# A change to a kernel

A Trainium2 kernel in raw Bass. Each change is traced through the code before it is run; then its result is given, and at the end why.

## The inputs

The reference program's inputs, by name, type and shape:

~~~text
L0_attn_query: float32 [1, 1024, 256]
L0_attn_w_q: float32 [256, 2048]
L0_attn_b_q: float32 [2048]
L0_attn_w_k: float32 [256, 2048]
L0_attn_b_k: float32 [2048]
L0_attn_w_v: float32 [256, 2048]
L0_attn_b_v: float32 [2048]
L0_attn_w_o: float32 [2048, 256]
L0_attn_b_o: float32 [256]
L0_ffn_gate_w: float32 [32, 256]
L0_ffn_gate_bias: float32 [32]
L0_ffn_w1: float32 [32, 256, 128]
L0_ffn_w2: float32 [32, 128, 256]
L0_ffn_w3: float32 [32, 256, 128]
L0_ffn_shared_gate: float32 [256, 256]
L0_ffn_shared_up: float32 [256, 256]
L0_ffn_shared_down: float32 [256, 256]
L0_c: float32 [1, 256]
L0_wmod: float32 [256, 1536]
L1_attn_Wqkv_w: float32 [4096, 256]
L1_attn_Wqkv_b: float32 [4096]
L1_attn_lambda_q1: float32 [128]
L1_attn_lambda_k1: float32 [128]
L1_attn_lambda_q2: float32 [128]
L1_attn_lambda_k2: float32 [128]
L1_attn_subln_w: float32 [256]
L1_attn_out_w: float32 [256, 2048]
L1_attn_out_b: float32 [256]
L1_ffn_gate_w: float32 [704, 256]
L1_ffn_up_w: float32 [704, 256]
L1_ffn_down_w: float32 [256, 704]
L1_ffn_gate_s: float32 [704]
L1_ffn_up_s: float32 [704]
L1_ffn_down_s: float32 [256]
L1_c: float32 [1, 256]
L1_wmod: float32 [256, 1536]
L2_attn_Wq: float32 [256, 256]
L2_attn_bq: float32 [256]
L2_attn_Wk: float32 [256, 256]
L2_attn_bk: float32 [256]
L2_attn_Wv: float32 [256, 256]
L2_attn_bv: float32 [256]
L2_attn_Wo: float32 [256, 256]
L2_attn_bo: float32 [256]
L2_ffn_w_gate: float32 [1024, 256]
L2_ffn_w_up: float32 [1024, 256]
L2_ffn_w_down: float32 [256, 1024]
L2_c: float32 [1, 256]
L2_wmod: float32 [256, 1536]
L3_attn_W_in: float32 [256, 256]
L3_attn_b_in: float32 [256]
L3_attn_W_gx: float32 [8, 32, 16]
L3_attn_b_gx: float32 [8, 16]
L3_attn_W_ga: float32 [8, 32, 16]
L3_attn_b_ga: float32 [8, 16]
L3_attn_a_real: float32 [128]
L3_attn_a_imag: float32 [128]
L3_attn_W_out: float32 [256, 256]
L3_attn_b_out: float32 [256]
L3_ffn_W_base: float32 [256, 256]
L3_ffn_b_base: float32 [256]
L3_ffn_router_W: float32 [8, 256]
L3_ffn_A: float32 [8, 16, 256]
L3_ffn_Bw: float32 [8, 256, 16]
L3_c: float32 [1, 256]
L3_wmod: float32 [256, 1536]
~~~

## The kernel

This version passes the check below. Parts that the changes do not touch are left out, as marked.

~~~python
from contextlib import ExitStack
import numpy as np
import concourse.bass as bass
from concourse import mybir
F32 = mybir.dt.float32
BF16 = mybir.dt.bfloat16
U32 = mybir.dt.uint32
I32 = mybir.dt.int32
ALU = mybir.AluOpType
ACT = mybir.ActivationFunctionType
AX_X = mybir.AxisListType.X
P = 128
TOKENS = 1024
TILES = TOKENS // P
# ... lines 15 to 34 left out
class Core:
    def __init__(self, nc, ctx):
# ... lines 37 to 58 left out
        self.stats = sb("stats", [P, TILES, 6], F32)
# ... lines 60 to 67 left out
        self.norm_sems = {key: self.sem("norm_" + key) for key in
                          ("stats", "mv", "veps", "rstd", "xn", "transposed", "ht_kept",
# ... lines 70 to 93 left out
class Norm:
# ... lines 95 to 99 left out
    def stats(self, dve, i):
        core, s = self.core, self.s
        dve.bn_stats(core.stats[:, i, :], core.x[:, i, :]).then_inc(s["stats"], 1)
        dve.wait_ge(s["stats"], self.count(i))
        dve.bn_aggr(core.mv[:, i, :], core.stats[:, i, :]).then_inc(s["mv"], 1)
        dve.wait_ge(s["mv"], self.count(i))
        dve.tensor_scalar(core.veps[:, i:i + 1], core.mv[:, i, 1:2], LN_EPS, None, ALU.add).then_inc(s["veps"], 1)
# ... lines 107 to 111 left out
    def scale(self, dve, i):
        core, s = self.core, self.s
        dve.wait_ge(s["rstd"], self.count(i))
        dve.tensor_scalar(core.xn[:, i, :], core.x[:, i, :], core.mv[:, i, 0:1], core.rstd[:, i:i + 1],
                          ALU.subtract, ALU.mult).then_inc(s["xn"], 1)
    def turn(self, pe, i, banks):
        core, s = self.core, self.s
        pe.wait_ge(s["xn"], self.count(i))
        if i >= 2:
            pe.wait_ge(s["ht_kept"], self.count(i - 2))
        for k in range(KT):
            last = pe.transpose(banks[i % 2][:, k * P:k * P + P], core.xn[:, i, k * P:k * P + P], core.ident[:])
        last.then_inc(s["transposed"], 1)
    def keep(self, act, i, banks):
# ... lines 126 to 130 left out
        for k in range(KT):
            last = act.activation(core.ht[:, k, i * P:i * P + P], banks[i % 2][:, k * P:k * P + P], ACT.Identity,
                                  scale=modc[:, 2 * self.which, k:k + 1], bias=modc[:, 2 * self.which + 1, k:k + 1])
# ... lines 134 to 171 left out
        before = 5 * self.layer
# ... lines 173 to 187 left out
def start(core, A):
    nc = core.nc
    norm = Norm(core, 0)
    mod = Modulation(core, 0, 4, 5)
    banks = [core.ps[:, b, :] for b in range(2)]
    with ExitStack() as ctx:
# ... lines 194 to 219 left out
        def _(dve):
            dve.wait_ge(core.s_x, 16)
            for i in range(TILES):
                norm.stats(dve, i)
                if i >= 1:
                    norm.scale(dve, i - 1)
# ... lines 226 to 228 left out
            norm.scale(dve, TILES - 1)
# ... lines 230 to 236 left out
        def _(pe):
            pe.wait_ge(s_const, 8)
            mod.products(pe)
            for i in range(TILES):
                norm.turn(pe, i, banks)
def causal_blocks(i):
    return i + 1
def attention_l0(core, A, norm):
    nc = core.nc
    HEADS, HD = 16, 128
    PAIRS = HEADS // 2
    STEPS = 2 * TILES
# ... lines 249 to 253 left out
    before = [sum(chunks[:s]) for s in range(STEPS + 2)]
# ... lines 255 to 260 left out
    index_of = {(b, what): n for n, b, what in GROUPS.values()}
    FIRST = ((0, "k0"), (0, "q0"), (0, "k1"), (0, "q1"), (0, "v0"), (0, "v1"), (1, "k0"))
    NG, NF = len(GROUPS), len(FIRST)
    with ExitStack() as ctx:
        w = carve(core.early, *2 * [(3 * KT * HD + 2,)])
        probs, probs_t, *qt = carve(core.arena, (2, TOKENS), (2, TILES, P), (TOKENS,), (TOKENS,))
        bias_v = core.sb("bias_v", [P, HEADS], F32, ctx)
# ... lines 268 to 272 left out
        att = core.sb("att", [P, HEADS, TOKENS], F32, ctx)
        wo = core.sb("wo", [P, HEADS, D], F32, ctx)
# ... lines 275 to 286 left out
        turned = core.sem("turned", ctx)
        turned_kept = core.sem("turned_kept", ctx)
        valued = core.sem("valued", ctx)
        att_kept = core.sem("att_kept", ctx)
# ... lines 291 to 295 left out
        T = [ps[:, 4, :], ps[:, 5, :]]
# ... lines 297 to 301 left out
        def _(sp):
# ... lines 303 to 313 left out
            sp.dma_start(w[1][:], A["l0_wqkv"][HEADS - 1]).then_inc(w_sem[1], 16)
            sp.wait_ge(att_kept, 4 * PAIRS + 1)
            core.load_arena(sp, A, 0)
        @block.tensor
        def _(pe):
# ... lines 319 to 336 left out
            def scores(p, s):
                b, i = (s // TILES) % 2, s % TILES
                pe.wait_ge(exped, STEPS * p + s - 2 + 1 + CREDIT)
                n = causal_blocks(i) * P
                for c in range(0, n, BANK):
                    e = min(n, c + BANK)
                    pe.matmul(S[s % 2][:, c:e], qt[b][:, i * P:i * P + P], kt[b][:, c:e], start=True, stop=(e < n))
                pe.matmul(S[s % 2][:, n - P:n], core.ident_bf[:], core.causal_bf[:], start=False,
                          stop=True).then_inc(scored, 1)
            def transposes(p, s):
                i = s % TILES
                pe.wait_ge(normed, STEPS * p + s + 1)
                for c in range(chunks[s]):
                    pe.wait_ge(turned_kept, PER_PAIR * p + before[s] + c - 2 + 1 + CREDIT)
                    tb = T[(before[s] + c) % 2]
# ... lines 352 to 354 left out
                    last.then_inc(turned, 1)
            def values(p, s):
                b, i = s // TILES, s % TILES
                if i % 4 == 0:
                    pe.wait_ge(att_kept, 4 * p + s // 4 + 1)
                for j in range(causal_blocks(i)):
                    if j % 4 == 0:
                        pe.wait_ge(turned_kept, PER_PAIR * p + before[s] + j // 4 + 1 + CREDIT)
                    last = pe.matmul(V[:, (i % 4) * P:(i % 4) * P + P], v[b][:, j, :], probs_t[:, s % 2, j, :],
                                     start=(j == 0), stop=(j == causal_blocks(i) - 1))
                last.then_inc(valued, 1)
            def pair(p, is_last):
                for s in range(2, STEPS + 2):
# ... lines 368 to 371 left out
                    if s < STEPS or not is_last:
                        scores(p, s)
# ... lines 374 to 386 left out
                    values(p, s - 2)
            pe.sem_inc(valued, CREDIT)
            pe.wait_ge(core.early_in, 16)
            for n, (b, what) in enumerate(FIRST):
                group(b, what, n)
                if n == 5:
                    pe.wait_ge(kept, 4)
                    scores(0, 0)
                    scores(0, 1)
# ... lines 396 to 400 left out
            pe.wait_ge(att_kept, 4 * PAIRS + 1)
            for i in range(TILES):
                if i >= 2:
                    pe.wait_ge(added, i - 1)
                for h in range(HEADS):
                    last = pe.matmul(S[i % 2][:, 0:D], att[:, h, i * P:i * P + P], wo[:, h, :],
                                     start=(h == 0), stop=(h == HEADS - 1))
                last.then_inc(outed, 1)
                if i >= 1:
                    norm.turn(pe, i - 1, T)
            norm.turn(pe, TILES - 1, T)
        @block.scalar
        def _(act):
            act.sem_inc(exped, CREDIT)
# ... lines 415 to 426 left out
            def exps(p, s):
                n = causal_blocks(s % TILES) * P
                act.wait_ge(maxed, STEPS * p + s + 1)
                if s >= 2:
                    act.wait_ge(turned, turned_by(p, s - 2))
                act.activation(probs[:, s % 2, 0:n], S[s % 2][:, 0:n], ACT.Exp, bias=nmax[:, s % 2:s % 2 + 1],
                               accum_out=rsum[:, s % 2:s % 2 + 1]).then_inc(exped, 1)
            def pair(p, is_last):
                for s in range(2, STEPS + 2 * (not is_last)):
                    exps(p, s)
# ... lines 437 to 440 left out
            for n, (b, what) in enumerate(FIRST):
                if what[0] != "q":
                    keep(b, what, n)
                if n == 5:
                    exps(0, 0)
                    exps(0, 1)
# ... lines 447 to 449 left out
            for i in range(TILES):
                norm.keep(act, i, T)
# ... lines 452 to 456 left out
        def _(dve):
            dve.sem_inc(turned_kept, CREDIT)
            dve.sem_inc(att_kept, 1)
# ... lines 460 to 467 left out
            def keep_att(p, s):
                dve.wait_ge(valued, STEPS * p + s + 1 + CREDIT)
                h, c = 2 * p + s // TILES, (s % TILES) // 4
                dve.tensor_scalar(att[:, bass.ds(h, 1), c * BANK:c * BANK + BANK].rearrange("p a t -> p (a t)"), V,
                                  bias_v[:, bass.ds(h, 1)], None, ALU.add).then_inc(att_kept, 1)
            def maxes(p, s):
                n = causal_blocks(s % TILES) * P
                dve.wait_ge(scored, STEPS * p + s + 1)
                dve.tensor_reduce(nmax[:, s % 2:s % 2 + 1], S[s % 2][:, 0:n], AX_X, ALU.max,
                                  negate=True).then_inc(maxed, 1)
            def scale_rows(p, s):
                n = causal_blocks(s % TILES) * P
                dve.wait_ge(exped, STEPS * p + s + 1 + CREDIT)
                dve.reciprocal(rinv[:, s % 2:s % 2 + 1], rsum[:, s % 2:s % 2 + 1]).then_inc(inverted, 1)
                dve.wait_ge(inverted, STEPS * p + s + 1)
                dve.tensor_scalar(probs[:, s % 2, 0:n], probs[:, s % 2, 0:n], rinv[:, s % 2:s % 2 + 1], None,
                                  ALU.mult).then_inc(normed, 1)
            def keep_turned(p, s):
                i = s % TILES
                for c in range(chunks[s]):
                    m = min(4, causal_blocks(i) - 4 * c)
                    dve.wait_ge(turned, PER_PAIR * p + before[s] + c + 1)
                    if c == 0:
                        dve.wait_ge(valued, STEPS * p + s - 2 + 1 + CREDIT)
                    dve.tensor_copy(probs_t[:, s % 2, 4 * c:4 * c + m, :],
                                    T[(before[s] + c) % 2][:, 0:m * P].rearrange("p (t d) -> p t d", t=m)
                                    ).then_inc(turned_kept, 1)
            def pair(p, is_last):
                for s in range(2, STEPS + 2):
                    if s < STEPS or not is_last:
                        maxes(p, s)
                    if s - 1 < STEPS or not is_last:
                        keep_turned(p, s - 1)
                    if s < STEPS or not is_last:
                        scale_rows(p, s)
                    if s in GROUPS and GROUPS[s][2][0] == "q" and not (is_last and s >= TILES):
                        keep_q(GROUPS[s][1], GROUPS[s][2], NG * p + NF + GROUPS[s][0])
                    if (s - 2) % 4 == 3:
                        keep_att(p, s - 2)
# ... lines 507 to 510 left out
            maxes(0, 0)
            scale_rows(0, 0)
            maxes(0, 1)
            keep_turned(0, 0)
            scale_rows(0, 1)
# ... lines 516 to 520 left out
def add_gated(dve, core, which, b, b_loaded, loaded, gated, gated_done, outs, outed, added, norm):
# ... lines 522 to 527 left out
    for i in range(TILES):
# ... lines 529 to 532 left out
        if norm is not None:
            dve.wait_ge(gated_done, 2 + i + 1)
            norm.stats(dve, i)
            norm.scale(dve, i)
EXPERTS, TOP, GROUPS_OF, TOP_GROUPS, GROUP = 32, 4, 4, 2, 8
# ... lines 538 to 559 left out
def route(core, A, slots_in, idx, wk, shared, picked, wexp, loaded):
    nc = core.nc
    x, xn, ht, ps = core.x, core.xn, core.ht, core.ps
    with ExitStack() as ctx:
# ... lines 564 to 566 left out
        scores = buf("scores", [P, TILES, EXPERTS])
# ... lines 568 to 597 left out
        step = core.sem("route_step", ctx)
# ... lines 599 to 679 left out
        def _(act):
            act.wait_ge(gated, 1)
            act.activation(scores[:].rearrange("p t e -> p (t e)"), logits, ACT.Sigmoid).then_inc(sigmoid_done, 1)
# ... lines 683 to 692 left out
        def _(dve):
            done = [0]
            def after(ins):
                ins.then_inc(step, 1)
                done[0] += 1
                dve.wait_ge(step, done[0])
# ... lines 699 to 705 left out
            after(dve.tensor_tensor(sc[:], scores[:], gbias[:].rearrange("p (a e) -> p a e", a=1).to_broadcast([P, TILES, EXPERTS]), ALU.add))
# ... lines 707 to 742 left out
            for i in range(TILES):
                last = dve.tensor_tensor(prod[:, i, :, :], hot[:, i, :, :], scores[:, i:i + 1, :].to_broadcast([P, TOP, EXPERTS]), ALU.mult)
# ... lines 745 to 768 left out
def experts(core, A, slots_in, slots_out, wexp, loaded):
# ... lines 770 to 773 left out
    with ExitStack() as ctx:
# ... lines 775 to 781 left out
        turned = core.sem("e_turned", ctx)
# ... lines 783 to 791 left out
        T = [ps[:, b, 0:D].rearrange("p (k t) -> p k t", k=KT) for b in range(2)]
# ... lines 793 to 804 left out
        def _(pe):
            pe.sem_inc(downed, CREDIT)
            pe.sem_inc(upped, CREDIT)
            def turn(g, r):
                q = RING * g + r
                pe.wait_ge(rows_loaded[r], 16 * (g + 1))
                pe.wait_ge(bt_kept, q - 2 + 1 + CREDIT)
                for k in range(KT):
                    last = pe.transpose(T[r % 2][:, k, :], rows[r][:, k * P:k * P + P], core.ident[:])
                last.then_inc(turned, 1)
# ... lines 815 to 833 left out
            def round_(g, is_last):
                for r in range(RING):
                    if r + 1 < RING:
                        turn(g, r + 1)
                    elif not is_last:
                        turn(g + 1, 0)
# ... lines 840 to 843 left out
            turn(0, 0)
# ... lines 845 to 848 left out
        def _(act):
            act.sem_inc(bt_kept, CREDIT)
            def keep_turned(g, r):
                q = RING * g + r
                act.wait_ge(turned, q + 1)
                act.wait_ge(upped, q - 2 + 1 + CREDIT)
                for k in range(KT):
                    last = act.activation(bt[r % 2][:, k, :], T[r % 2][:, k, :], ACT.Identity,
                                          scale=core.modc[:, 2, k:k + 1], bias=core.modc[:, 3, k:k + 1])
                last.then_inc(bt_kept, 1)
# ... lines 859 to 863 left out
            def round_(g, is_last):
                for r in range(RING):
                    if r + 1 < RING:
                        keep_turned(g, r + 1)
                    elif not is_last:
                        keep_turned(g + 1, 0)
# ... lines 870 to 875 left out
            keep_turned(0, 0)
# ... lines 877 to 880 left out
        def _(dve):
            dve.sem_inc(hid_done, CREDIT)
            dve.sem_inc(res_kept, CREDIT)
# ... lines 884 to 912 left out
def combine(core, slots_out, idx, wk, shared, picked, norm):
    nc = core.nc
    with ExitStack() as ctx:
        gathered = [core.sem(f"gathered{i}", ctx) for i in range(TILES // 2)]
        step = core.sem("c_step", ctx)
# ... lines 918 to 933 left out
        def _(pe):
            for i in range(TILES):
                norm.turn(pe, i, banks)
# ... lines 937 to 941 left out
        def _(dve):
            n = 0
            for i in range(TILES):
                if i % 2 == 0:
                    dve.wait_ge(gathered[i // 2], 2 * 16 * TOP)
                for k in range(TOP):
                    j = i * TOP + k
                    dve.scalar_tensor_tensor(out=shared[:, i, :], in0=picked[:, j, :], scalar=wk[:, j:j + 1],
                                             in1=shared[:, i, :], op0=ALU.mult, op1=ALU.add).then_inc(step, 1)
                    n += 1
                    dve.wait_ge(step, n)
                dve.tensor_tensor(shared[:, i, :], shared[:, i, :], core.gate[:, 1, :], ALU.mult).then_inc(step, 1)
                n += 1
                dve.wait_ge(step, n)
                dve.tensor_tensor(core.x[:, i, :], core.x[:, i, :], shared[:, i, :], ALU.add).then_inc(step, 1)
                n += 1
                dve.wait_ge(step, n)
                norm.stats(dve, i)
                if i >= LAG:
                    norm.scale(dve, i - LAG)
            for i in range(TILES - LAG, TILES):
                norm.scale(dve, i)
def attention_l1(core, A, norm):
    nc = core.nc
    GROUPS, HD, MAPS = 4, 128, 2
    VD = 2 * HD
    STEPS = 2 * TILES
# ... lines 969 to 972 left out
    LAST = STEPS + 2
    chunks = [(causal_blocks(s % TILES) + 3) // 4 for s in range(LAST + 1)]
# ... lines 975 to 988 left out
    for s in range(3, LAST + 1):
# ... lines 990 to 997 left out
    with ExitStack() as ctx:
# ... lines 999 to 1037 left out
        turned = core.sem("turned", ctx)
# ... lines 1039 to 1050 left out
        T = [ps[:, 4, :], ps[:, 5, :]]
# ... lines 1052 to 1064 left out
        def turn_bank(g, kind, t, c):
            return T[turn_no(0 if not isinstance(g, int) else g, kind, t, c) % 2]
        def active(t, is_last):
            return t < STEPS or not is_last
# ... lines 1069 to 1097 left out
        def _(pe):
# ... lines 1099 to 1119 left out
            def scores(g, s, m):
                b, i = (s // TILES) % 2, s % TILES
                pe.wait_ge(exped, MICRO * g + MAPS * (s - 1) + m + 1 + CREDIT)
                n = causal_blocks(i) * P
                for c in range(0, n, BANK):
                    e = min(n, c + BANK)
                    pe.matmul(S[m][:, c:e], q[b][m][:, i * P:i * P + P], k[m][:, c:e], start=True, stop=(e < n))
                pe.matmul(S[m][:, n - P:n], core.ident_bf[:], core.causal_bf[:], start=False,
                          stop=True).then_inc(scored, 1)
            def turn(g, t):
                pe.wait_ge(mixed_done, STEPS * g + t + 1 + CREDIT)
                for c in range(chunks[t]):
                    n = turn_no(g, "p", t, c)
                    to = turn_bank(g, "p", t, c)
                    pe.wait_ge(turned_kept, n - 2 + 1 + CREDIT)
                    for j in range(4 * c, min(4 * c + 4, causal_blocks(t % TILES))):
                        last = pe.transpose(to[:, (j % 4) * P:(j % 4) * P + P], mixed[:, t % 2, j * P:j * P + P],
                                            core.ident[:])
                    last.then_inc(turned, 1)
            def turn_out(g, t):
# ... lines 1140 to 1145 left out
                last.then_inc(turned, 1)
            def values(g, t):
                pe.wait_ge(o_kept, STEPS * g + t + 1)
                n = causal_blocks(t % TILES)
                for j in range(n):
                    if j % 4 == 0:
                        pe.wait_ge(turned_kept, turn_no(g, "p", t, j // 4) + 1 + CREDIT)
                    last = pe.matmul(O, mixed_t[:, t % 2, j, :], v[:, j, :], start=(j == 0), stop=(j == n - 1))
                last.then_inc(valued, 1)
            def kv_group(g, is_last):
                for s in range(3, LAST + 1):
# ... lines 1157 to 1164 left out
                    if active(s, is_last):
                        for m in range(MAPS):
                            scores(g, s, m)
                    if active(s - 1, is_last):
                        turn(g, s - 1)
# ... lines 1170 to 1184 left out
                    if active(s - 2, is_last):
                        values(g, s - 2)
# ... lines 1187 to 1189 left out
            pe.sem_inc(valued, CREDIT)
            pe.sem_inc(turned, 2)
            for n, what in enumerate(FIRST):
# ... lines 1193 to 1195 left out
                if n == 4:
                    pe.wait_ge(kept, 4)
                    for m in range(MAPS):
                        scores(0, 0, m)
            for s in (1, 2):
                for m in range(MAPS):
                    scores(0, s, m)
                turn(0, s - 1)
            pe.wait_ge(kept, NF - 1)
            values(0, 0)
# ... lines 1206 to 1210 left out
            for i in range(TILES):
# ... lines 1212 to 1217 left out
                if i >= 1:
                    norm.turn(pe, i - 1, T)
            norm.turn(pe, TILES - 1, T)
        @block.scalar
        def _(act):
            act.sem_inc(exped, CREDIT)
            act.sem_inc(o_kept, 1)
# ... lines 1225 to 1234 left out
            def exps(g, s, m):
                n = causal_blocks(s % TILES) * P
                act.wait_ge(maxed, MICRO * g + MAPS * s + m + 1)
                act.wait_ge(mixed_done, STEPS * g + s - 2 + 1 + CREDIT)
                act.activation(ex[:, s % 2, m, 0:n], S[m][:, 0:n], ACT.Exp, bias=nmax[:, s % 2, m:m + 1],
                               accum_out=rsum[:, s % 2, m:m + 1]).then_inc(exped, 1)
            def keep_o(g, t):
# ... lines 1242 to 1245 left out
                act.activation(osq[:, t % 2, :], o[:, t % 2, :], ACT.Square, scale=float(VD) ** -0.5,
                               accum_out=ssq[:, t % 2:t % 2 + 1]).then_inc(squared, 1)
            def kv_group(g, is_last):
                for s in range(3, LAST + 1):
                    if active(s, is_last):
                        for m in range(MAPS):
                            exps(g, s, m)
# ... lines 1253 to 1255 left out
                    if active(s - 2, is_last):
# ... lines 1257 to 1262 left out
            for s in range(3):
                for m in range(MAPS):
                    exps(0, s, m)
# ... lines 1266 to 1269 left out
            for i in range(TILES):
                norm.keep(act, i, T)
# ... lines 1272 to 1289 left out
        def _(dve):
            dve.sem_inc(turned_kept, CREDIT + 2)
            dve.sem_inc(mixed_done, CREDIT)
            dve.sem_inc(on_done, CREDIT)
            dve.wait_ge(lam_loaded, 32)
            for j in range(2):
                dve.tensor_tensor_reduce(out=lam_rows[:, 2 * j, :], in0=lam_rows[:, 2 * j, :], in1=lam_rows[:, 2 * j + 1, :],
                                         scale=1.0, scalar=0.0, op0=ALU.mult, op1=ALU.add,
# ... lines 1298 to 1317 left out
            def maxes(g, s):
                n = causal_blocks(s % TILES) * P
                for m in range(MAPS):
                    dve.wait_ge(scored, MICRO * g + MAPS * s + m + 1)
                    dve.tensor_reduce(nmax[:, s % 2, m:m + 1], S[m][:, 0:n], AX_X, ALU.max,
                                      negate=True).then_inc(maxed, 1)
            def turned_by(g, kind, t):
                return turn_no(g, kind, t, chunks[t] - 1 if kind == "p" else 0) + 1
            def mix(g, s):
# ... lines 1327 to 1336 left out
                if s >= 2:
                    dve.wait_ge(turned, turned_by(g, "p", s - 2))
                dve.scalar_tensor_tensor(out=mixed[:, b, 0:n], in0=ex[:, b, 0, 0:n], scalar=rinv[:, b, 0:1],
                                         in1=ex[:, b, 1, 0:n], op0=ALU.mult, op1=ALU.add).then_inc(mixed_done, 1)
            def keep_turned(g, t):
                for c in range(chunks[t]):
                    m = min(4, causal_blocks(t % TILES) - 4 * c)
                    dve.wait_ge(turned, turn_no(g, "p", t, c) + 1)
                    if c == 0:
                        dve.wait_ge(valued, STEPS * g + t - 2 + 1 + CREDIT)
                    dve.tensor_copy(mixed_t[:, t % 2, 4 * c:4 * c + m, :],
                                    turn_bank(g, "p", t, c)[:, 0:m * P].rearrange("p (t d) -> p t d", t=m)
                                    ).then_inc(turned_kept, 1)
            def scale_rows(g, t):
                dve.wait_ge(rms_done, STEPS * g + t + 1)
                dve.wait_ge(turned, turned_by(g, "o", t - 2))
                dve.tensor_scalar(on[:, t % 2, :], o[:, t % 2, :], rms[:, t % 2:t % 2 + 1], None,
                                  ALU.mult).then_inc(on_done, 1)
            def keep_out(g, t):
                dve.wait_ge(turned, turn_no(g, "o", t, 0) + 1)
# ... lines 1357 to 1361 left out
            def kv_group(g, is_last):
                for s in range(3, LAST + 1):
                    if active(s, is_last):
                        maxes(g, s)
                    scale_rows(g, s - 3)
                    if active(s - 1, is_last):
                        keep_turned(g, s - 1)
                    if active(s, is_last):
# ... lines 1370 to 1377 left out
            for s in range(3):
                maxes(0, s)
                if s > 0:
                    keep_turned(0, s - 1)
# ... lines 1382 to 1387 left out
def swiglu(core, A, hidden, scaled, run, units_before, norm):
# ... lines 1389 to 1394 left out
    with ExitStack() as ctx:
# ... lines 1396 to 1412 left out
        def _(pe):
# ... lines 1414 to 1423 left out
            def down(c):
                pe.wait_ge(s["hid_done"], units_before + NF * (c + 1))
                for j in range(4):
# ... lines 1427 to 1434 left out
                    if c == 1:
                        for t in ((0, 1), (2, 3), (4,), (5, 6))[j]:
                            norm.turn(pe, t, turn_banks)
# ... lines 1438 to 1444 left out
            norm.turn(pe, TILES - 1, turn_banks)
        @block.scalar
        def _(act):
# ... lines 1448 to 1450 left out
            for n, (c, f) in enumerate(UNITS):
# ... lines 1452 to 1455 left out
                act.activation(sil[0:m, n % 2, :], ps[0:m, 2 * (n % 2), :], ACT.Silu,
                               scale=scales[0:m, 0, f:f + 1] if scaled else 1.0).then_inc(s["silued"], 1)
# ... lines 1458 to 1464 left out
        def _(dve):
# ... lines 1466 to 1485 left out
            def add(c):
                for j in range(4):
# ... lines 1488 to 1493 left out
                    norm.stats(dve, i)
                    if c == 1:
                        norm.scale(dve, i)
# ... lines 1497 to 1500 left out
            for i in range(4):
                norm.scale(dve, i)
            add(1)
def ffn_l1(core, A, norm):
    swiglu(core, A, 704, True, 0, 0, norm)
def ffn_l2(core, A, norm):
    swiglu(core, A, 1024, False, 1, 2 * len(range(0, 704, P)), norm)
def attention_l2(core, A, norm):
    nc = core.nc
    HEADS, HD = 4, 64
    STEPS = 2 * HEADS
    ROUNDS = TILES // 2
    SCALE = 0.5
    x, ht, ps = core.x, core.ht, core.ps
    with ExitStack() as ctx:
        w, bias = carve(core.early, (3, KT, D), (3, KT))
        wo = core.sb("wo", [P, KT, D], F32, ctx)
        bo = core.sb("bo", [P, D], F32, ctx)
        qt = core.sb("qt", [P, KT, TOKENS], F32, ctx)
        kt = core.sb("kt", [P, KT, TOKENS], F32, ctx)
        v = core.sb("v", [P, TILES, D], F32, ctx)
        qc = core.sb("qc", [P, 2, KT, P], F32, ctx)
        probs = core.sb("probs", [P, 2, TOKENS], F32, ctx)
        probs_t = core.sb("probs_t", [P, 2, TILES, P], F32, ctx)
        nmax = core.sb("nmax", [P, 2], F32, ctx)
        rsum = core.sb("rsum", [P, 2], F32, ctx)
        rinv = core.sb("rinv", [P, 2], F32, ctx)
        att = core.sb("att", [P, 2, KT, P], F32, ctx)
        gated = core.sb("gated", [P, 2, D], F32, ctx)
        wo_loaded = core.sem("wo_loaded", ctx)
        projected = core.sem("projected", ctx)
        kept = core.sem("kept", ctx)
        q_copied = core.sem("q_copied", ctx)
        scored = core.sem("scored", ctx)
        maxed = core.sem("maxed", ctx)
        exped = core.sem("exped", ctx)
        inverted = core.sem("inverted", ctx)
        normed = core.sem("normed", ctx)
        turned = core.sem("turned", ctx)
        turned_kept = core.sem("turned_kept", ctx)
        valued = core.sem("valued", ctx)
        att_kept = core.sem("att_kept", ctx)
        outed = core.sem("outed", ctx)
# ... lines 1544 to 1550 stand in the diff
        O = ps[:, 7, 0:D]
        GROUPS = [(part, m, c) for m in range(KT) for c in range(CHUNKS) for part in (0, 1)] + [(2, c, 0) for c in range(4)]
        block = ctx.enter_context(nc.Block(no_gpsimd_drain=True))
        @block.sync
        def _(sp):
            sp.dma_start(wo[:], A["l2_wo"]).then_inc(wo_loaded, 16)
            sp.dma_start(bo[:], A["l2_bo"].to_broadcast([P, D])).then_inc(wo_loaded, 16)
            core.load_arena(sp, A, 2)
# ... lines 1559 to 1565 stand in the diff
                if n >= 4:
                    pe.wait_ge(kept, n - 3)
                W = ps[:, 4 + n % 4, :]
                if part < 2:
                    for k in range(KT):
                        last = pe.matmul(W, w[:, part, k, m * P:m * P + P], ht[:, k, c * BANK:c * BANK + BANK],
                                         start=(k == 0), stop=(k == KT - 1))
                else:
                    for j in range(2):
                        t = (2 * m + j) * P
                        for k in range(KT):
                            last = pe.matmul(W[:, j * D:j * D + D], ht[:, k, t:t + P], w[:, part, k, :],
                                             start=(k == 0), stop=(k == KT - 1))
                last.then_inc(projected, 1)
            pe.wait_ge(kept, len(GROUPS))
            def scores(g, u):
                h, slot = u % HEADS, (u // HEADS) % 2
                if h == 0:
                    pe.wait_ge(q_copied, 2 * g + u // HEADS + 1)
                pe.wait_ge(exped, STEPS * g + u - 2 + 1 + CREDIT)
                r = HD * (h % 2)
                for c in range(CHUNKS):
                    last = pe.matmul(S[u % 2][:, c * BANK:c * BANK + BANK], qc[r:r + HD, slot, h // 2, :],
                                     kt[r:r + HD, h // 2, c * BANK:c * BANK + BANK], start=True, stop=True)
                last.then_inc(scored, 1)
            def turn(g, u):
                pe.wait_ge(normed, STEPS * g + u + 1)
                for c in range(2):
                    pe.wait_ge(turned_kept, 2 * (STEPS * g + u) + c - 2 + 1 + CREDIT)
                    for j in range(4):
                        last = pe.transpose(T[c][:, j * P:j * P + P], probs[:, u % 2, (4 * c + j) * P:(4 * c + j + 1) * P],
                                            core.ident[:])
                    last.then_inc(turned, 1)
            def values(g, u):
                h = u % HEADS
                if h == 0:
                    pe.wait_ge(att_kept, 2 * g + u // HEADS + 1)
                r = HD * (h % 2)
                for j in range(TILES):
                    if j % 4 == 0:
                        pe.wait_ge(turned_kept, 2 * (STEPS * g + u) + j // 4 + 1 + CREDIT)
                    last = pe.matmul(V[r:r + HD, h // 2, :], v[:, j, h * HD:h * HD + HD], probs_t[:, u % 2, j, :],
                                     start=(j == 0), stop=(j == TILES - 1))
                last.then_inc(valued, 1)
            def out(g, t):
                pe.wait_ge(att_kept, 2 * g + t + 1 + 1)
                pe.wait_ge(gated_done, 2 * g + t + 1)
                for k in range(KT):
# ... lines 1614 to 1637 stand in the diff
                    continue
                act.wait_ge(projected, n + 1)
                act.wait_ge(kept, n)
                W = ps[:, 4 + n % 4, :]
                if part == 1:
                    act.activation(kt[:, m, c * BANK:c * BANK + BANK], W, ACT.Identity,
                                   bias=bias[:, 1, m:m + 1]).then_inc(kept, 1)
                else:
                    act.activation(v[:, 2 * m:2 * m + 2, :], W.rearrange("p (t d) -> p t d", t=2),
# ... lines 1647 to 1653 stand in the diff
                act.wait_ge(valued, STEPS * g + HEADS * (t + 1) + CREDIT)
                act.wait_ge(outed, 2 * g + t - 1 + 1)
# ... lines 1656 to 1669 stand in the diff
            for i in range(TILES):
                norm.keep(act, i, T)
        @block.gpsimd
        def _(pool):
            for i in range(TILES):
                norm.root(pool, i)
        @block.vector
        def _(dve):
            dve.sem_inc(turned_kept, CREDIT)
            dve.sem_inc(gated_done, 1)
            dve.wait_ge(core.early_in, 48)
            for n, (part, m, c) in enumerate(GROUPS):
                if part:
                    continue
                dve.wait_ge(projected, n + 1)
                if n > 0:
                    dve.wait_ge(kept, n)
                dve.tensor_scalar(qt[:, m, c * BANK:c * BANK + BANK], ps[:, 4 + n % 4, :], bias[:, 0, m:m + 1], SCALE,
                                  ALU.add, ALU.mult).then_inc(kept, 1)
            dve.wait_ge(wo_loaded, 32)
            dve.tensor_tensor(gated[:, 0, :], core.gate[:, 0, :], bo[:], ALU.mult).then_inc(bo_done, 1)
            dve.wait_ge(bo_done, 1)
            dve.tensor_tensor(x[:], x[:], gated[:, 0:1, :].to_broadcast([P, TILES, D]), ALU.add).then_inc(bo_done, 1)
            dve.wait_ge(bo_done, 2)
            dve.wait_ge(kept, len(GROUPS))
            def copy_q(g, t):
                tile = 2 * g + t
                at = slice(tile * P, tile * P + P) if isinstance(g, int) else bass.ds(tile * P, P)
                dve.tensor_copy(qc[:, t % 2, :, :], qt[:, :, at]).then_inc(q_copied, 1)
            def maxes(g, u):
                dve.wait_ge(scored, STEPS * g + u + 1)
                dve.tensor_reduce(nmax[:, u % 2:u % 2 + 1], S[u % 2], AX_X, ALU.max, negate=True).then_inc(maxed, 1)
            def scale_rows(g, u):
                dve.wait_ge(exped, STEPS * g + u + 1 + CREDIT)
                dve.reciprocal(rinv[:, u % 2:u % 2 + 1], rsum[:, u % 2:u % 2 + 1]).then_inc(inverted, 1)
                dve.wait_ge(inverted, STEPS * g + u + 1)
                dve.tensor_scalar(probs[:, u % 2, :], probs[:, u % 2, :], rinv[:, u % 2:u % 2 + 1], None,
# ... lines 1707 to 1713 stand in the diff
                                    T[c].rearrange("p (t d) -> p t d", t=4)).then_inc(turned_kept, 1)
            def add(g, t):
                dve.wait_ge(outed, 2 * g + t + 1 + 1)
                dve.tensor_tensor(gated[:, t, :], O, core.gate[:, 0, :], ALU.mult).then_inc(gated_done, 1)
                dve.wait_ge(gated_done, 2 * g + t + 1 + 1)
# ... lines 1719 to 1755 stand in the diff
def recurrence_l3(core, A, norm):
    nc = core.nc
    x, ht, ps = core.x, core.ht, core.ps
    FRAMES = TOKENS // FRAME
    with ExitStack() as ctx:
        def buf(name, shape=(P, TOKENS), dt=F32):
            return core.sb("r_" + name, list(shape), dt, ctx)
        w_in, w_g, cols = carve(core.early, (KT, D), (2, KT, P), (6,))
        w_out = buf("w_out", (P, KT, D))
        b_out = buf("b_out", (P, D))
        xh = buf("xh", (P, KT, TOKENS))
        gx = buf("gx")
        ga = buf("ga")
        c = buf("c", (P, 16))
        r1 = buf("r1")
        r2 = buf("r2")
        th = buf("th")
        keep = buf("keep")
        phi = buf("phi")
        ends = buf("ends", (P, FRAMES))
        ends_k = buf("ends_k", (P, FRAMES))
        ends_f = buf("ends_f", (P, FRAMES))
        base = buf("base", (P, FRAMES + 1))
        ones = buf("ones", (P, FRAMES))
        f1 = buf("f1")
        f2 = buf("f2")
        k1 = buf("k1")
        k2 = buf("k2")
        sin1 = buf("sin1")
        cos1 = buf("cos1")
        sin2 = buf("sin2")
        cos2 = buf("cos2")
        zr = buf("zr")
        zi = buf("zi")
        m1 = buf("m1")
        m2 = buf("m2")
        sr = buf("sr")
        si = buf("si")
        h = buf("h", (P, KT, TOKENS))
        gated = buf("gated", (P, 2, D))
# ... lines 1796 to 1800 left out
        step = core.sem("r_step", ctx)
# ... lines 1802 to 1813 left out
        bo_done = core.sem("r_bo", ctx)
# ... lines 1815 to 1831 left out
        def _(pe):
# ... lines 1833 to 1848 left out
            for i in range(TILES):
# ... lines 1850 to 1855 left out
                if i >= 1:
                    norm.turn(pe, i - 1, turn_banks)
            norm.turn(pe, TILES - 1, turn_banks)
        @block.scalar
        def _(act):
# ... lines 1861 to 1871 left out
            act.activation(c[:, 2:3], c[:, 1:2], ACT.Exp, scale=-1.0).then_inc(a_exp, 1)
            act.wait_ge(c_ready, 2)
            act.activation(r2[:], ga[:], ACT.Exp, scale=c[:, 8:9]).then_inc(decayed, 1)
            act.activation(r1[:], ga[:], ACT.Exp, scale=c[:, 9:10]).then_inc(decayed, 1)
            for n, (dst, src) in enumerate(((cos2, f2), (sin2, f1))):
                act.wait_ge(angle, n + 1)
                act.activation(dst[:], src[:], ACT.Sin, scale=TURN).then_inc(waved, 1)
# ... lines 1879 to 1881 left out
            act.activation(sr[:], k1[:], ACT.Sqrt, scale=0.5).then_inc(rooted, 1)
            for n, (dst, src) in enumerate(((cos1, f2), (sin1, f1))):
                act.wait_ge(angle, n + 3)
                act.activation(dst[:], src[:], ACT.Sin, scale=TURN).then_inc(waved, 1)
# ... lines 1886 to 1888 left out
        def _(dve):
            done = [0]
            def after(ins):
                ins.then_inc(step, 1)
                done[0] += 1
                dve.wait_ge(step, done[0])
# ... lines 1895 to 1967 left out
            add_gated(dve, core, 0, b_out, out_loaded, 32, gated, bo_done, [ps[:, i % 4, 0:D] for i in range(TILES)],
                      outed, added, norm)
def lora_l3(core, A):
# ... lines 1971 to 1974 left out
    with ExitStack() as ctx:
# ... lines 1976 to 1987 left out
        step = core.sem("l_step", ctx)
        picked_done = core.sem("picked_done", ctx)
        turned = core.sem("l_turned", ctx)
# ... lines 1991 to 1993 left out
        bo_done = core.sem("l_bo", ctx)
# ... lines 1995 to 2001 left out
        def _(pe):
# ... lines 2003 to 2008 left out
            for i in range(TILES):
# ... lines 2010 to 2012 left out
                pe.transpose(ps[:, 3 + i % 2, 0:P], picked[:, i, :], core.ident[:]).then_inc(turned, 1)
# ... lines 2014 to 2022 left out
        def _(act):
            for i in range(TILES):
                act.wait_ge(turned, i + 1)
                act.activation(inner[:, i, :], ps[:, 3 + i % 2, 0:P], ACT.Copy).then_inc(inner_kept, 1)
        @block.vector
        def _(dve):
            done = [0]
            def after(ins):
                ins.then_inc(step, 1)
                done[0] += 1
                dve.wait_ge(step, done[0])
# ... lines 2034 to 2053 left out
            add_gated(dve, core, 1, b_base, core.arena_in, 64, gated, bo_done, [ps[:, 5 + i % 2, 0:D] for i in range(TILES)],
                      outed, added, None)
def pack(inputs):
# ... lines 2057 to 2067 left out
    out["l0_bv"] = a["L0_attn_b_v"].reshape(heads, hd).T
# ... lines 2069 to 2071 left out
    out["arena0"] = beside(rows_by_partition(a["L0_ffn_gate_w"].T), on_all(a["L0_ffn_gate_bias"]),
# ... lines 2073 to 2089 left out
    out["l1_subln"] = a["L1_attn_subln_w"].reshape(KT, P).T
    out["l1_wo"] = rows_by_partition(a["L1_attn_out_w"].T)
# ... lines 2092 to 2094 left out
    wd = np.pad(a["L1_ffn_down_w"].T, ((0, full - inter), (0, 0)))
    s = np.stack([np.pad(a[f"L1_ffn_{n}_s"], (0, full - inter)) for n in ("gate", "up")])
    out["arena1"] = beside(rows_by_partition(a["L1_ffn_gate_w"].T), rows_by_partition(a["L1_ffn_up_w"].T),
# ... lines 2098 to 2102 left out
    out["arena2"] = beside(*(rows_by_partition(a[f"L2_ffn_w_{n}"].T) for n in ("gate", "up", "down")))
# ... lines 2104 to 2114 left out
    out["arena3"] = beside(rows_by_partition(inner.T), rows_by_partition(a["L3_ffn_W_base"].T),
# ... lines 2116 to 2152 left out
~~~

## The check

Each version is built for the chip and then run in the instruction-level simulator with its race detector on. The run must end, and the outputs must be finite and agree with the reference within bounds. A version can fail by a data race, a semaphore race, a deadlock, NaN or inf, wrong values, a read of memory that it has not written, or a refusal by the build. The simulator fills memory that was never written with NaN and refuses most reads of bytes that still belong to an earlier tile. The race detector takes semaphore waits and drains, with what follows from them, as order. Queue order serves between TensorE's matmuls and transposes, except in the row-tile case below; on another engine it does not order a compute instruction's write after an earlier compute instruction's read, whatever the distance. It also counts as data races, when nothing orders them, two engines on one PSUM bank and 32-partition quadrant, reads included; two matmuls from different row tiles of one tiling mode into one bank and quadrant; and two Pool instructions in which different Q7 cores both read or both write the same 16 partitions, the cores being counted from each operand's start partition. A wait on an engine's compute instruction covers its earlier compute instructions. Most reads of SBUF or PSUM bytes last written under another tensor's name are refused, padding included.

## Change 1, to the kernel above

~~~diff
--- before.py
+++ after.py
@@ -1544,7 +1544,9 @@
         gated_done = core.sem("gated_done", ctx)
         bo_done = core.sem("bo_done", ctx)
         CREDIT = 2
-        TURN_CREDIT = 4
+        LAST = STEPS + 4
+        def active(u, is_last):
+            return u < STEPS or not is_last
         S = [ps[:, 0:2, :].rearrange("p a b -> p (a b)"), ps[:, 2:4, :].rearrange("p a b -> p (a b)")]
         T = [ps[:, 4, :], ps[:, 5, :]]
         V = ps[:, 6, 0:KT * P].rearrange("p (k q) -> p k q", k=KT)
@@ -1559,7 +1561,6 @@
         @block.tensor
         def _(pe):
             pe.sem_inc(valued, CREDIT)
-            pe.sem_inc(turned, TURN_CREDIT)
             pe.sem_inc(outed, 1)
             pe.wait_ge(core.early_in, 48)
             for n, (part, m, c) in enumerate(GROUPS):
@@ -1614,24 +1615,34 @@
                     last = pe.matmul(O, att[:, t, k, :], wo[:, k, :], start=(k == 0), stop=(k == KT - 1))
                 last.then_inc(outed, 1)
             def round_(g, is_last):
-                for u in range(1, STEPS + 1):
-                    if not (is_last and u == STEPS):
+                for u in range(HEADS, LAST):
+                    if active(u, is_last):
                         scores(g, u)
-                    turn(g, u - 1)
-                    if u == HEADS + 1:
-                        out(g, 0)
-                    values(g, u - 1)
-                out(g, 1)
-            scores(0, 0)
+                    if active(u - 1, is_last):
+                        turn(g, u - 1)
+                    if is_last and u == LAST - 2:
+                        for i in range(5):
+                            norm.turn(pe, i, T)
+                    if u == 7 or u == 11:
+                        out(g, u // 8)
+                    if active(u - 2, is_last):
+                        values(g, u - 2)
+            for u in range(HEADS):
+                scores(0, u)
+                if u >= 1:
+                    turn(0, u - 1)
+                if u >= 2:
+                    values(0, u - 2)
             pe.wait_ge(wo_loaded, 32)
             with pe.Fori(0, ROUNDS - 1) as g:
                 round_(g, False)
             round_(ROUNDS - 1, True)
-            for i in range(TILES):
+            for i in range(5, TILES):
                 norm.turn(pe, i, T)
         @block.scalar
         def _(act):
             act.sem_inc(exped, CREDIT)
+            act.sem_inc(att_kept, 1)
             act.wait_ge(core.early_in, 48)
             for n, (part, m, c) in enumerate(GROUPS):
                 if part == 0:
@@ -1647,7 +1658,8 @@
                                    ACT.Copy).then_inc(kept, 1)
             def exps(g, u):
                 act.wait_ge(maxed, STEPS * g + u + 1)
-                act.wait_ge(turned, 2 * (STEPS * g + u - 2) + 2 + TURN_CREDIT)
+                if u >= 2:
+                    act.wait_ge(turned, 2 * (STEPS * g + u - 2) + 2)
                 act.activation(probs[:, u % 2, :], S[u % 2], ACT.Exp, bias=nmax[:, u % 2:u % 2 + 1],
                                accum_out=rsum[:, u % 2:u % 2 + 1]).then_inc(exped, 1)
             def keep_att(g, t):
@@ -1656,14 +1668,14 @@
                 for k in range(KT):
                     last = act.activation(att[:, t, k, :], V[:, k, :], ACT.Identity, bias=bias[:, 2, k:k + 1])
                 last.then_inc(att_kept, 1)
-            exps(0, 0)
+            for u in range(HEADS):
+                exps(0, u)
             def round_(g, is_last):
-                for u in range(1, STEPS + 1):
-                    if not (is_last and u == STEPS):
+                for u in range(HEADS, LAST):
+                    if active(u, is_last):
                         exps(g, u)
-                    if u % HEADS == 0:
-                        keep_att(g, u // HEADS - 1)
-            act.sem_inc(att_kept, 1)
+                    if u == 5 or u == 9:
+                        keep_att(g, u // 8)
             with act.Fori(0, ROUNDS - 1) as g:
                 round_(g, False)
             round_(ROUNDS - 1, True)
@@ -1707,7 +1719,7 @@
                                   ALU.mult).then_inc(normed, 1)
             def keep_turned(g, u):
                 for c in range(2):
-                    dve.wait_ge(turned, 2 * (STEPS * g + u) + c + 1 + TURN_CREDIT)
+                    dve.wait_ge(turned, 2 * (STEPS * g + u) + c + 1)
                     if c == 0:
                         dve.wait_ge(valued, STEPS * g + u - 2 + 1 + CREDIT)
                     dve.tensor_copy(probs_t[:, u % 2, 4 * c:4 * c + 4, :],
@@ -1719,37 +1731,39 @@
                 tile = 2 * g + t
                 at = slice(tile, tile + 1) if isinstance(g, int) else bass.ds(tile, 1)
                 dve.tensor_tensor(x[:, at, :], x[:, at, :], gated[:, t:t + 1, :], ALU.add).then_inc(bo_done, 1)
+            def step(g, u, is_last):
+                if active(u, is_last):
+                    maxes(g, u)
+                if u >= 1 and active(u - 1, is_last):
+                    keep_turned(g, u - 1)
+                if active(u, is_last):
+                    scale_rows(g, u)
             def round_(g, is_last):
-                for u in range(1, STEPS + 1):
-                    if not (is_last and u == STEPS):
-                        if u == 1:
-                            copy_q(g, 1)
-                        if u == HEADS + 1 and not is_last:
-                            copy_q(g, 2)
-                        maxes(g, u)
-                    keep_turned(g, u - 1)
-                    if not (is_last and u == STEPS):
-                        scale_rows(g, u)
-                    if is_last and u <= TILES - 2:
-                        norm.stats(dve, u - 1)
-                        norm.scale(dve, u - 1)
-                    if u == HEADS + 1:
+                for u in range(HEADS, LAST):
+                    if u == 6 and not is_last:
+                        copy_q(g, 2)
+                    if u == 10 and not is_last:
+                        copy_q(g, 3)
+                    step(g, u, is_last)
+                    if u == 7:
                         add(g, 0)
-                    if is_last and u == TILES:
-                        dve.wait_ge(bo_done, 2 + TILES - 1)
-                        norm.stats(dve, TILES - 2)
-                        norm.scale(dve, TILES - 2)
+                    if is_last:
+                        if u == 10:
+                            dve.wait_ge(bo_done, 2 + TILES - 1)
+                        if u < 11:
+                            norm.stats(dve, u - HEADS)
+                            norm.scale(dve, u - HEADS)
                 add(g, 1)
-                if is_last:
-                    dve.wait_ge(bo_done, 2 + TILES)
-                    norm.stats(dve, TILES - 1)
-                    norm.scale(dve, TILES - 1)
             copy_q(0, 0)
-            maxes(0, 0)
-            scale_rows(0, 0)
+            copy_q(0, 1)
+            for u in range(HEADS):
+                step(0, u, False)
             with dve.Fori(0, ROUNDS - 1) as g:
                 round_(g, False)
             round_(ROUNDS - 1, True)
+            dve.wait_ge(bo_done, 2 + TILES)
+            norm.stats(dve, TILES - 1)
+            norm.scale(dve, TILES - 1)
 ROUND = 1.5 * 2.0 ** 23
 TURN = 6.283185
 FRAME = 64
~~~

### Trace

1. The diff in order.
 - `TURN_CREDIT` goes; `LAST = STEPS + 4` and `active` are added.
 - PE no longer increments `turned` by 4.
 - PE `round_` runs u in `range(HEADS, LAST)`: scores at u, turn at u-1, values at u-2. `out` is at u 7 and 11, and five `norm.turn` calls move into the last round. A prologue does u 0..3, and the tail does `norm.turn` 5..7.
 - ACT raises `att_kept` by 1 at its start. `exps` waits on `turned` without credit for u>=2. `keep_att` is at u 5 and 9.
 - DVE `keep_turned` waits without credit. `step` and a new `round_` place `copy_q` at 6 and 10 and `add(g, 0)` at 7. Stats and scale come for tiles 0..6 at u 4..10, and tile 7 comes at the end.

2. Coverage. HEADS=4, STEPS=8, ROUNDS=4, LAST=12.
 - Scores: the prologue gives 0..3; g=0..2 give 8g+4..8g+11, so up to 27; the last round gives 28..31. Total 32.
 - Turns: the prologue gives 0..2; rounds give 8g+3..8g+10; the last gives 27..31.
 - Values: the prologue gives 0, 1; rounds give 8g+2..8g+9; the last gives 26..31.
 - DVE maxes, keeps and scales and ACT exps have the same ranges. Nothing is lost or doubled.

3. `turned` counts. Each turn adds 2, and `norm.turn` increments `s["transposed"]` instead. Turn n leaves 2n+2. `exps` waits `2 * (STEPS * g + u - 2) + 2`, which is turn n-2, the last reader of `probs[:, u % 2]`. u=0 and 1 have no earlier reader. `keep_turned` waits 2n+c+1, exactly chunk c. All three uses of the credit are gone with its definition, so no name is left undefined.

4. Can the three-stage pipeline deadlock? Take step n.
 - PE `scores` n waits `exped` n-2+1+2, so exps n-2. That needs turn n-4, from PE step n-3.
 - `turn` n-1 needs `normed` n-1 from DVE step n-1, whose exps n-1 needs turn n-3 from PE step n-2.
 - `values` n-2 needs `turned_kept` of n-2 from DVE step n-1.
 - DVE step n waits on scores n, turn n-1 and values n-3, all at or before PE step n with their own needs earlier.
 The cross edges always lead backwards.

5. Are the two-slot buffers safe?
 - S[u%2]: scores n follows exps n-2, which follows maxes n-2. Row tiles: r is 64*(h%2), and h and u have equal parity. So S[0] only sees rows 0..63 and S[1] only rows 64..127, and no bank gets two row tiles.
 - `nmax`: maxes n follows scored n, hence exps n-2.
 - `rsum`: exps n follows turn n-2, hence `normed` n-2.
 - `rinv`: the reciprocal of n follows exped n, turn n-2 and the multiply of n-2. This is a semaphore chain, not DVE queue order.
 - `probs_t`: `keep_turned` n waits `valued` for n-2.
 - T[c]: turn n waits `turned_kept` 2n+c+1. With the credit of 2 that is keep n-1, chunk c.

6. `qc`. Both slots are filled before the loop. `copy_q(g, 2)` at u=6 overwrites slot 0, read by scores 0..3; `maxes(g, 5)` has already waited `scored`. `copy_q(g, 3)` at u=10 overwrites slot 1, read by u 4..7, after maxes 9. The counts reach 2g+3 and 2g+4. Scores u=8 waits 2g+3, and the next round's u=4 waits 2(g+1)+2 = 2g+4. The last round waits 8, and copies total 2+6=8. The last tile copied is 2*2+3=7, in range.

7. V in bank 6. Values(0,0) waits `att_kept` 1, now reached in the PE prologue; the moved `act.sem_inc(att_kept, 1)` precedes all ACT work, so it is met. `keep_att(g, 0)` at ACT u=5 waits `valued` 8g+4+2, values 3, done in PE step 5. Values 4 in PE step 6 waits 2g+2, exactly that keep. `keep_att(g, 1)` at u=9 waits values 7 (PE step 9), and values 8 in PE step 10 waits 2g+3. PE and ACT do not meet in this bank.

8. `att` and O. `keep_att` waits `outed` 2g+t: credit 1 plus the outs through the previous user of that slot, 2(g-1)+t. `out(g, 0)` at PE 7 waits `att_kept` 2g+2 and `gated_done` 2g+1; `out(g, 1)` at 11 waits 2g+3 and 2g+2. `add(g, 0)` at DVE 7 supplies the latter. `add(g, 1)` waits `outed` 2g+3. PE step 11 needs only `normed` 10 from DVE step 10, so no cycle forms.

9. Does `gated[:, t]` get rewritten while the old x add still reads it? DVE order does not cover it. Between the two stand maxes, ACT exps and DVE's `exped` wait; the later maxes increment covers the earlier x add, and ACT's wait carries it back. The initial slot-0 use is closed by `dve.wait_ge(bo_done, 2)`.

10. x and the early norm. Stats of tiles 0..5 at u 4..9 read additions from rounds 0..2. Tile 5 was written by `add(2, 1)`, then the active step 4 ran through an `exped` wait. Tile 6 is read at u=10 after `bo_done` 2+7=9: 2 initial plus tiles 0..6. Tile 7 is read after 10. Each count is attainable on DVE.

11. The riskiest new access is `norm.turn` 0..4 into T at PE u=10 of the last round. The last `keep_turned`, n=31, reads T[0] and T[1]. PE's values 31 at u=9 waits `turned_kept` 2*31+1+1+2 = 66, which is both chunks plus credit. DVE has left both banks.

12. Does that block hang? Turn 4 needs xn(4), scaled by DVE at u=8, before `add(3, 1)` needs `outed`. Turns 2..4 need `ht_kept` 0..2. ACT gets there after `keep_att(3, 1)`, whose waits are values 31 at PE u=9 and `outed` 7, given by credit plus six outs. Then PE reaches `out(3, 1)`; `gated_done` 8 has come from `add(3, 0)`. Tiles 5..7 follow in order. Pool roots need only DVE's `veps` in tile order. The bodies of `root` and part of `keep` are left out, but their calls keep the same indices and order.

13. Projection banks 4..7 meet the earlier turn and values only after PE's `pe.wait_ge(kept, len(GROUPS))`. The new operands are the old tiles at the same shapes, so nothing new is illegal or unwritten.

14. Weighing: the counts agree at both prologue and tail, and no unordered access appeared. The riskiest is the norm transpose into T inside the last round, closed by the `turned_kept` wait in `values`. The forecast is a pass.

Verdict before the run: it passes the check (chance of passing: 92 in 100).

### Result

The version passed the check.

## Why change 1 passed

A near version deadlocked:

~~~text
DeadlockException: Deadlock detected!
simulate(): machine quiescent with 14 timeline(s) still parked — deadlock:
  Core 0: PE waits for ACT, ACT waits for DVE, DVE waits for PE.
  The program has branches, so an instruction said to be still to come may never run.
  Core 0: PE is stuck at I-7315 (EventSemaphore, just before kernel.py:1608): att_kept_2 (Sem219) is 0 and must be >= 1. ACT I-7880 (EventSemaphore, just after kernel.py:1662) would add 1, but comes 2 instructions after I-7878, where ACT is stuck; 4 more instructions would add 
~~~

From that version to this one:

~~~diff
--- before.py
+++ after.py
@@ -1643,4 +1643,5 @@
         def _(act):
             act.sem_inc(exped, CREDIT)
+            act.sem_inc(att_kept, 1)
             act.wait_ge(core.early_in, 48)
             for n, (part, m, c) in enumerate(GROUPS):
@@ -1676,5 +1677,4 @@
                     if u == 5 or u == 9:
                         keep_att(g, u // 8)
-            act.sem_inc(att_kept, 1)
             with act.Fori(0, ROUNDS - 1) as g:
                 round_(g, False)
~~~

The most breakable place is the first `values(0, 0)`, which the change moves into PE's prologue at u=2. With h=0 it waits `att_kept` >= 2*0+0+1 = 1, and on PE `scores(0, 3)` comes behind it. The 1 is not from a real copy of V, since the first `keep_att(0, 0)` runs at u=5. It comes only from `act.sem_inc(att_kept, 1)`, which now stands at the head of ACT's stream, before anything ACT waits for.

In the near version that increment came after `for u in range(HEADS): exps(0, u)`. Its message shows the cycle: PE stuck with `att_kept` at 0 where >= 1 is needed, and ACT two instructions short of the increment. ACT is likely at `exps(0, 3)`, which waits `maxed` 4. That needs DVE's `maxes(0, 3)`, which waits `scored` 4, and so PE's `scores(0, 3)`. The message says PE waits for ACT, ACT for DVE, DVE for PE; the exact calls are read from the code.

The rule comes from code and message: a starting credit must be given before its own engine's first wait that depends on the waiter's later work, behind the wait for that credit. Past the prologue, `values` 4 waits 2g+2 from `keep_att(g, 0)`, which waits for values 3 and for `outed` 2g, met by the starting credit and outs of the earlier rounds.

On a chip. No chip run of this version is shown, and a pass in the simulator leaves that open.

The trace in hindsight. The forecast was right. Step 7 decided it: the moved `act.sem_inc(att_kept, 1)` "precedes all ACT work, so it is met", the very line by which the near version differs. Step 4 supports it for the waits of the three-stage pipeline.

Step 8 has one false phrase: "PE step 11 needs only `normed` 10 from DVE step 10". Outside the last round that step also waits `exped` for `scores(g, 11)` and `turned_kept` for `turn(g, 10)` and `values(g, 9)`; in every round it waits `att_kept` 2g+3 and `gated_done` 2g+2 for `out(g, 1)`, and in the last round these two are its only waits. DVE supplies its part by step 10, so the no-cycle finding stands.

Step 12 rested partly on the left-out bodies of `root` and `keep`; the pass settles for the simulator that they neither hang nor race there.

To carry over. When a loop is software-pipelined with a prologue, find each wait in the new prologue that only a starting `sem_inc` can meet. Check that the increment stands on its engine before any wait that depends on the waiting engine's later work.
